# Two graph-convolution layers followed by two attention layers, batch by batch

A Trainium2 kernel in raw Bass, and a series of changes to it. Each change is traced through the code, then its result is given.

`graph_phase` writes its result to `x_mid`; `attention_phase` then runs `JOBS = 2 * B` jobs, one per attention layer and batch, each of `UNITS = 64` steps (8 heads by 8 query tiles). In a step the tensor engine issues `scores` for two units ahead, at most one block through `g_ps`, `transposes` of the current unit and `values` of an earlier group of four units. The vector engine masks scores and finishes blocks, the scalar engine does the exponentials, the copies into `ot_sb` and, shared with the vector engine, those into `PT`, the pool handles `move_v` and the `epilogue`, and the sync engine loads heads and loads and stores `xe`. Counting semaphores order the engines: `pt_done` counts copies into `PT` (plus one starting increment), `av_done` counts `values` calls, `g_free` counts freed blocks, and `xe_in`, `xe_biased`, `epi_done` and `x_stored` guard the three `xe` buffers.

## The inputs

The reference program's inputs, by name, type and shape:

~~~text
x: float32 [8, 1024, 256]
adj: float32 [1024, 1024]
L0_gnn_weight: float32 [256, 256]
L0_gnn_bias: float32 [256]
L1_gnn_weight: float32 [256, 256]
L1_gnn_bias: float32 [256]
L2_gnn_w_qkv: float32 [256, 768]
L2_gnn_w_proj: float32 [256, 256]
L2_gnn_b_proj: float32 [256]
L2_gnn_ln_gamma: float32 [256]
L2_gnn_ln_beta: float32 [256]
L3_gnn_Wq: float32 [256, 256]
L3_gnn_bq: float32 [256]
L3_gnn_Wk: float32 [256, 256]
L3_gnn_bk: float32 [256]
L3_gnn_Wv: float32 [256, 256]
L3_gnn_bv: float32 [256]
L3_gnn_Wo: float32 [256, 256]
L3_gnn_bo: float32 [256]
~~~

## The kernel

This version passes the check below. Parts that the changes do not touch are left out, as marked.

~~~python
from contextlib import ExitStack
import concourse.bass as bass
from concourse import mybir
F32 = mybir.dt.float32
F32R = mybir.dt.float32r
ALU = mybir.AluOpType
ACT = mybir.ActivationFunctionType
AX_X = mybir.AxisListType.X
P = 128
EPS = 1e-5
HEADS = 8
BIG = 3.0e38
def wait_apart(eng, begun, sem, value):
    value = value if isinstance(value, int) else eng.to_reg(value)
    eng.wait_ge(begun, 1)
    eng.wait_ge(sem, value)
def make_identity(nc, pool, ident, made):
    nc.gpsimd.memset(ident[:], 0.0).then_inc(made, 1)
    pool.wait_ge(made, 1)
    nc.gpsimd.affine_select(out=ident[:], in_=ident[:], compare_op=ALU.not_equal, fill=1.0, base=0,
                            pattern=[[-1, P]], channel_multiplier=1).then_inc(made, 1)
def graph_phase(nc, a, x_mid, mask):
    B, N, D = a["x"].shape
    NT, DC = N // P, D // P
    HALF = N // 2
    HT = HALF // P
    SLOTS = 4
    ROUNDS = B // SLOTS
    YG = 2 * DC
    with ExitStack() as ctx:
        def sb(name, shape, dt=F32):
            return ctx.enter_context(nc.sbuf_tensor("g_" + name, shape, dt))
        def sem(name):
            return ctx.enter_context(nc.semaphore("g_" + name))
# ... lines 35 to 58 left out
        ps = [ctx.enter_context(nc.psum_tensor(f"g_ps{i}", [P, 512], F32)) for i in range(8)]
# ... lines 60 to 86 left out
        AT = 2 * NT
        def job_of(m):
            return m % 4 // 2, 2 * (m // 4) + m % 2, m % 2
        def x_rows(dram, batch):
            return dram[batch].rearrange("(t p) d -> p t d", p=P)
# ... lines 92 to 111 left out
        @block.tensor
        def _(pe):
            mm = nc.tensor.matmul
            pe.wait_ge(made, 2)
            for n in range(AT):
                m, nh = n % NT, n // NT
                pe.wait_ge(adj_in[nh], 16 * HT)
                if n >= 8:
                    pe.wait_ge(at_free, n - 7)
                for i in range(HT):
                    last = nc.tensor.transpose(ps[n % 8][:, i * P:(i + 1) * P],
                                               mask[:, nh * HT + i, m * P:(m + 1) * P], ident[:])
                last.then_inc(at_mm, 1)
            def split_product(out, stat, mov, first, final):
                (s_hi, s_lo), (m_hi, m_lo) = stat, mov
                mm(out, s_hi, m_hi, start=first, stop=False)
                mm(out, s_hi, m_lo, start=False, stop=False)
                return mm(out, s_lo, m_hi, start=False, stop=final)
            def y_group(job, g, s):
                nh, c = g // DC, g % DC
                pe.wait_ge(y_free, 4 * job + g + 1)
                for m in range(NT):
                    stat = (h_hi[s][:, m, c * P:(c + 1) * P], h_lo[s][:, m, c * P:(c + 1) * P])
                    mov = (adjT_hi[:, m, nh * HALF:(nh + 1) * HALF], adjT_lo[:, m, nh * HALF:(nh + 1) * HALF])
                    last = split_product(y_ps[g][:], stat, mov, m == 0, m == NT - 1)
                last.then_inc(y_mm, 1)
            def w_blocks(job, layer, qs):
                for q in qs:
                    pe.wait_ge(y_free, 4 * job + DC * (q // 2 + 1) + 4)
                    pe.wait_ge(w_free, 4 * job + q + 1)
                    for i in range(2):
                        t = 2 * q + i
                        for c in range(DC):
                            stat = (yT_hi[:, c, t * P:(t + 1) * P], yT_lo[:, c, t * P:(t + 1) * P])
                            mov = (w_hi[:, layer, c, :], w_lo[:, layer, c, :])
                            last = split_product(w_ps[q][:, i * D:(i + 1) * D], stat, mov, c == 0, c == DC - 1)
                    last.then_inc(w_mm, 1)
            pe.wait_ge(at_free, AT)
            pe.wait_ge(w_split, 1)
            with pe.Fori(0, ROUNDS) as rnd:
                for m in range(8):
                    job = 8 * rnd + m
                    layer, _, s = job_of(m)
                    pe.wait_ge(h_done, job + 1)
                    y_group(job, 0, s)
                    if m > 0:
# ... lines 158 to 180 left out
        @block.gpsimd
        def _(pool):
            make_identity(nc, pool, ident, made)
            nc.gpsimd.memset(half_neg[:], -0.5).then_inc(made, 1)
            pool.wait_ge(made, 3)
            chain = 0
            for job in range(8 * ROUNDS):
                layer, s, _ = job_of(job % 8)
                pool.wait_ge(mv_done, job + 1)
                nc.gpsimd.tensor_scalar(var_eps[:], mv[:, :, 1], EPS, None, ALU.add).then_inc(ln_chain, 1)
                pool.wait_ge(ln_chain, chain + 1)
                nc.gpsimd.tensor_tensor(rstd[:], var_eps[:], half_neg[:], op=ALU.pow).then_inc(ln_chain, 1)
                if layer:
                    pool.wait_ge(ln_chain, chain + 2)
                    nc.gpsimd.tensor_tensor(rstd[:], rstd[:], deg_is[:], op=ALU.mult).then_inc(ln_chain, 1)
                chain += 2 + layer
                if job == 1:
                    pool.wait_ge(deg_done, NT)
                    nc.gpsimd.tensor_scalar(deg_floor[:], deg[:], 1e-30, None, ALU.max).then_inc(r_chain, 1)
                    nc.gpsimd.tensor_scalar(deg_pos[:], deg[:], 0.0, None, ALU.is_gt).then_inc(r_chain, 1)
                    pool.wait_ge(r_chain, 2)
                    nc.gpsimd.tensor_tensor(deg_is[:], deg_floor[:], half_neg[:], op=ALU.pow).then_inc(r_chain, 1)
                    pool.wait_ge(r_chain, 3)
                    nc.gpsimd.tensor_tensor(deg_is[:], deg_is[:], deg_pos[:], op=ALU.mult).then_inc(r_chain, 1)
                    pool.wait_ge(r_chain, 4)
                pool.wait_ge(hn_done, job + 1)
                if job == 0:
                    pool.wait_ge(w_in, 64)
                nc.gpsimd.tensor_tensor(x_sb[s][:], x_sb[s][:],
                                        bias[:, layer:layer + 1, :].to_broadcast([P, NT, D]), op=ALU.add).then_inc(xb_done, 1)
        @block.vector
        def _(dve):
            def rstd_steps(job):
                return 2 * (job + 1) + 2 * (job // 4) + max(0, job % 4 - 1)
            def ln_stats(job):
                layer, s, _ = job_of(job % 8)
                if layer == 0:
                    dve.wait_ge(x_in[s], 16 * (job // 8 + 1))
                else:
                    dve.wait_ge(w_free, 4 * job)
                for t in range(NT):
                    nc.vector.bn_stats(stats[:, t, :], x_sb[s][:, t, :]).then_inc(stat_done, 1)
                dve.wait_ge(stat_done, 8 * job + 8)
                for t in range(NT):
                    last = nc.vector.bn_aggr(mv[:, t, :], stats[:, t, :])
                last.then_inc(mv_done, 1)
# ... lines 227 to 244 left out
            def y_lo(job, g):
                nh, c = g // DC, g % DC
                dve.wait_ge(y_hi_done, 4 * job + g + 1)
                cols = slice(nh * HALF, (nh + 1) * HALF)
                nc.vector.tensor_tensor(yT_lo[:, c, cols], y_ps[g][:], yT_hi[:, c, cols].bitcast(F32),
                                        op=ALU.subtract).then_inc(y_free, 1)
            def add_out(job, qs):
                layer, s, _ = job_of(job % 8)
                dve.wait_ge(xb_done, job + 1)
                for q in qs:
                    dve.wait_ge(w_mm, 4 * job + q + 1)
                    for i in range(2):
                        t = 2 * q + i
                        last = nc.vector.scalar_tensor_tensor(
                            out=x_sb[s][:, t, :], in0=w_ps[q][:, i * D:(i + 1) * D],
                            scalar=deg_is[:, t:t + 1] if layer else 1.0, in1=x_sb[s][:, t, :],
                            op0=ALU.mult, op1=ALU.add)
                    last.then_inc(w_free, 1)
# ... lines 263 to 272 left out
            for t in range(NT):
                nc.vector.memset(spare[:, t:t + 1], 0.0).then_inc(y_free if t < 4 else w_free, 1)
            jobs = 8 * ROUNDS
            for job in range(jobs):
# ... lines 277 to 294 left out
UNITS = 64
EARLY = [(5, ("norm", 3)), (6, ("turn", 0)), (8, ("out", 0)), (9, ("turn", 1)), (11, ("out", 1)),
         (12, ("turn", 2)), (14, ("out", 2)), (15, ("turn", 3)), (17, ("out", 3))]
MID = [(18, ("qk", 1, 0, 0)), (20, ("qk", 1, 1, 0)), (21, ("norm", 0)), (22, ("qk", 1, 0, 1)),
       (24, ("qk", 1, 1, 1)), (37, ("norm", 1)), (53, ("norm", 2))]
NEXT = [(38, ("h", 0, 0)), (39, ("h", 0, 1)), (40, ("h", 1, 0)), (41, ("h", 1, 1)),
        (43, ("v", 0)), (45, ("v", 1)), (46, ("v", 2)), (48, ("v", 3)),
        (50, ("qk", 0, 0, 0)), (51, ("qk", 0, 1, 0)), (54, ("qk", 0, 0, 1)), (55, ("qk", 0, 1, 1))]
PER_JOB = len(EARLY) + len(MID) + len(NEXT)
def blocks_of(first, core, more):
    table = sorted((EARLY if not first else []) + (MID if core else []) + (NEXT if more else []))
    skip = len(EARLY) if first else 0
    return {step: (skip + i, what) for i, (step, what) in enumerate(table)}
def attention_phase(nc, a, x_mid, x_mid2, out, mask):
    B, N, D = a["x"].shape
    NT, DC = N // P, D // P
    HD = D // HEADS
    HALF = N // 2
    HT = HALF // P
    JOBS = 2 * B
    SCALE = float(HD) ** -0.5
    GH = P // HD
    RING = 4
    XE = 3
    with ExitStack() as ctx:
        def sb(name, shape, dt=F32):
            return ctx.enter_context(nc.sbuf_tensor("t_" + name, shape, dt))
        def sem(name):
            return ctx.enter_context(nc.semaphore("t_" + name))
        def pb(name, width):
            return ctx.enter_context(nc.psum_tensor("t_" + name, [P, width], F32))
# ... lines 326 to 341 left out
        T = [sb(f"T{i}", [P, N]) for i in range(RING)]
        PT = [sb(f"PT{i}", [P, 4, NT, P]) for i in range(2)]
# ... lines 344 to 365 left out
        g_ps = pb("g_ps", 512)
        made = sem("made")
        raw_in = [sem(f"raw_in{i}") for i in range(2)]
        bias_in = sem("bias_in")
# ... lines 370 to 386 left out
        tr_done = [sem(f"tr_done{i}") for i in range(2)]
        pt_done = [sem(f"pt_done{i}") for i in range(2)]
        av_done = sem("av_done")
        ot_done = sem("ot_done")
        rinv_done = sem("rinv_done")
# ... lines 392 to 405 left out
        FIRST_BLOCKS = len(NEXT)
        def block_at(job, k):
            return PER_JOB * job + FIRST_BLOCKS - len(EARLY) + k
        def jobs(eng, body):
            body(0, 0, None, 0)
            with eng.Fori(1, B - 1) as job:
                body(job, 0, 0, 0)
            body(B - 1, 0, 0, 1)
            body(B, 1, 0, 1)
            with eng.Fori(B + 1, JOBS - 1) as job:
                body(job, 1, 1, 1)
            body(JOBS - 1, 1, 1, None)
        def tail_block(k):
            return block_at(JOBS, k) - len(NEXT)
        def x_of(layer, batch):
            return (x_mid, x_mid2)[layer][batch]
        @block.sync
        def _(sp):
# ... lines 424 to 437 left out
            def load_head(job, h, slot_free, staged):
                s, rows = h % 2, slice((h % GH) * HD, (h % GH + 1) * HD)
                if slot_free is not None:
                    wait_apart(sp, raw_in[0], s_done, slot_free)
                if staged is not None:
                    sp.wait_ge(g_free, staged)
                for part in range(4):
                    dst = slice(part * HD, (part + 1) * HD)
                    sp.dma_start(q4[s][dst, :].bitcast(F32), (st_hi, st_lo)[part // 2][0][rows, :].bitcast(F32)).then_inc(head_in[s], 16)
                    sp.dma_start(k4[s][dst, :].bitcast(F32), (st_hi, st_lo)[part % 2][1][rows, :].bitcast(F32)).then_inc(head_in[s], 16)
            def load_xe(job, layer, p):
                batch = job - B * layer
                sp.dma_start(xe[p % XE][:], x_of(layer, batch)[2 * p * P:2 * (p + 1) * P, :]
                             .rearrange("(t p) d -> p t d", p=P)).then_inc(xe_in[p], 16)
            def store(job, layer, p, n):
                batch = job - B * layer
                if layer == 0:
                    wait_apart(sp, raw_in[0], epi_done, 4 * job + p + 1)
                else:
                    wait_apart(sp, raw_in[0], g_free, n + 1)
                sp.dma_start((x_mid2, out)[layer][batch, 2 * p * P:2 * (p + 1) * P, :]
                             .rearrange("(t p) d -> p t d", p=P), xe[p % XE][:]).then_inc(x_stored, 16)
            def after_store(job, p):
                wait_apart(sp, raw_in[0], x_stored, 16 * (4 * job + p + 1))
            def body(job, layer, before, after):
                table = blocks_of(before is None, True, after is not None)
                at = {what: block_at(job, k) for k, what in table.values()}
                if before is not None:
                    for p in range(XE):
                        load_xe(job - 1, before, p)
                if after is not None:
                    wait_apart(sp, raw_in[0], v_moved, job + 1)
                    sp.dma_start(xa[:], x_of(after, job + 1 - B * after).rearrange("(t p) d -> p t d", p=P)).then_inc(xa_in, 16)
                load_head(job, 2, UNITS * job + 8, None)
                if before is not None:
                    store(job - 1, before, 0, at[("out", 0)])
                    after_store(job - 1, 0)
                    load_xe(job - 1, before, 3)
                load_head(job, 3, UNITS * job + 16, None)
                if before is not None:
                    store(job - 1, before, 1, at[("out", 1)])
                    store(job - 1, before, 2, at[("out", 2)])
                    store(job - 1, before, 3, at[("out", 3)])
                for h in range(4, HEADS):
                    load_head(job, h, UNITS * job + 8 * (h - 1), at[("qk", 1, 1, 1)] + 1 if h == 4 else None)
                if before is not None:
                    after_store(job - 1, 3)
                if after is not None:
# ... lines 486 to 492 left out
            for p in range(XE):
                load_xe(JOBS - 1, 1, p)
            for p in range(4):
                store(JOBS - 1, 1, p, at[("out", p)])
                if p == 0:
                    after_store(JOBS - 1, p)
                    load_xe(JOBS - 1, 1, XE)
            after_store(JOBS - 1, 3)
        @block.tensor
        def _(pe):
            mm = nc.tensor.matmul
            def split_product(dst, stat, mov, first, final):
                (s_hi, s_lo), (m_hi, m_lo) = stat, mov
                mm(dst, s_hi, m_hi, start=first, stop=False)
                mm(dst, s_hi, m_lo, start=False, stop=False)
                return mm(dst, s_lo, m_hi, start=False, stop=final)
            def scores(job, u, wait):
                job, u = (job + 1, u - UNITS) if u >= UNITS else (job, u)
                h, qt = u // NT, u % NT
                if qt == 0:
                    pe.wait_ge(head_in[h % 2], 128 * (4 * job + h // 2 + 1))
                if wait is not None:
                    pe.wait_ge(t_done, wait)
                for half in range(2):
                    cols = slice(half * HALF, (half + 1) * HALF)
                    last = mm(s_ps[u % 2][:, cols], q4[h % 2][:, qt * P:(qt + 1) * P], k4[h % 2][:, cols],
                              start=True, stop=True)
                last.then_inc(s_done, 1)
            def transposes(job, u):
                pe.wait_ge(p_done, UNITS * job + u + 1)
                for half in range(2):
                    pe.wait_ge(pt_done[half], UNITS * job + u + 1)
                    for i in range(HT):
                        kt = half * HT + i
                        last = nc.tensor.transpose(pt_ps[half][:, i * P:(i + 1) * P],
                                                   T[u % RING][:, kt * P:(kt + 1) * P], ident[:])
                    last.then_inc(tr_done[half], 1)
            def values(job, u):
                gr = u // 4 - 1 if u >= 4 else UNITS // 4 - 1
                h, col = gr // 2, gr % 4
                if u % 4 == 0:
                    pe.wait_ge(pt_done[0], UNITS * job + u + 1)
                    pe.wait_ge(pt_done[1], UNITS * job + u + 1)
                    if gr == UNITS // 8:
                        pe.wait_ge(v_moved, job + 1)
                    if col == 0:
                        pair_no = 4 * job + gr // 4 if u >= 4 else 4 * job - 1
                        if not (isinstance(job, int) and pair_no == 0):
                            pe.wait_ge(ot_done, pair_no)
                for kt in range(2 * (u % 4), 2 * (u % 4) + 2):
                    for j in range(4):
                        last = mm(ot_ps[j * HD:(j + 1) * HD, col * P:(col + 1) * P],
                                  v_sb[:, kt, h * HD:(h + 1) * HD], PT[gr % 2][:, j, kt, :],
                                  start=kt == 0, stop=kt == NT - 1)
                last.then_inc(av_done, 1)
            def one_block(n, what, layer, job_of_h):
                if not (isinstance(n, int) and n == 0):
                    pe.wait_ge(g_free, n)
                kind = what[0]
                if kind == "norm":
                    for i in range(4):
                        last = nc.tensor.transpose(g_ps[:, i * P:(i + 1) * P], ot_sb[:, i * P:(i + 1) * P], ident[:])
                elif kind == "turn":
                    for i in range(4):
                        t, c = 2 * what[1] + i // DC, i % DC
                        last = nc.tensor.transpose(g_ps[:, i * P:(i + 1) * P], o_sb[:, t, c * P:(c + 1) * P], ident[:])
                elif kind == "out":
                    for i in range(2):
                        for c in range(DC):
                            at = slice((DC * i + c) * P, (DC * i + c + 1) * P)
                            cols = slice(3 * D, 4 * D)
                            last = split_product(g_ps[:, i * D:(i + 1) * D], (oT_hi[:, at], oT_lo[:, at]),
                                                 (w_hi[layer][:, c, cols], w_lo[layer][:, c, cols]), c == 0, c == DC - 1)
                elif kind == "h":
                    c, nh = what[1:]
                    pe.wait_ge(hn_done, 8 * job_of_h + 4 * nh + 4)
                    for i in range(HT):
                        last = nc.tensor.transpose(g_ps[:, i * P:(i + 1) * P],
                                                   xa[:, nh * HT + i, c * P:(c + 1) * P], ident[:])
                elif kind == "qk":
                    g, w, nh = what[1:]
                    cols, toks = slice(w * D + g * P, w * D + (g + 1) * P), slice(nh * HALF, (nh + 1) * HALF)
                    for c in range(DC):
                        last = split_product(g_ps[:], (w_hi[layer][:, c, cols], w_lo[layer][:, c, cols]),
                                             (hT_hi[:, c, toks], hT_lo[:, c, toks]), c == 0, c == DC - 1)
                else:
                    cols = slice(2 * D, 3 * D)
                    for i in range(2):
# ... lines 581 to 584 left out
                last.then_inc(g_mm, 1)
            def body(job, layer, before, after):
                table = blocks_of(before is None, True, after is not None)
                for u in range(UNITS):
                    if u + 2 < UNITS or after is not None:
                        scores(job, u + 2, UNITS * job + u + 1)
                    if u in table:
                        k, what = table[u]
                        lay = before if (u, what) in EARLY else after if (u, what) in NEXT else layer
                        if what[0] == "norm":
                            pe.wait_ge(ot_done, 4 * job + what[1] + 1 if what[1] < 3 else 4 * job)
                        one_block(block_at(job, k), what, lay, job + 1)
                    transposes(job, u)
                    if u >= 4 or before is not None:
                        values(job, u)
            pe.wait_ge(made, 3)
            for n, (_, what) in enumerate(NEXT):
                if n == 4:
                    pe.wait_ge(w_split, 1)
                one_block(n, what, 0, 0)
            pe.wait_ge(w_split, 2)
            scores(0, 0, None)
            scores(0, 1, None)
            jobs(pe, body)
            for u in range(4):
                values(JOBS, u)
            for k, what in blocks_of(False, False, False).values():
                if what[0] == "norm":
                    pe.wait_ge(ot_done, 4 * JOBS)
                one_block(tail_block(k), what, 1, None)
        @block.scalar
        def _(act):
            copy = nc.scalar.activation
            def hi_part(n, what, layer, job):
                kind = what[0]
                if kind == "h":
                    c, nh = what[1:]
                    act.wait_ge(g_mm, n + 1)
                    copy(hT_hi[:, c, nh * HALF:(nh + 1) * HALF], g_ps[:], ACT.Relu).then_inc(h_hi_done, 1)
                elif kind == "qk":
                    g, w, nh = what[1:]
                    if not (g == 0 and isinstance(job, int) and job == 0):
                        for s in range(2):
                            act.wait_ge(head_in[s], 128 * (4 * job + 2 * g))
                    act.wait_ge(g_mm, n + 1)
                    copy(st_hi[w][:, nh * HALF:(nh + 1) * HALF], g_ps[:], ACT.Identity,
                         bias=b_qk[:, layer, w, g:g + 1]).then_inc(qk_hi_done, 1)
                elif kind == "turn":
                    act.wait_ge(g_mm, n + 1)
                    copy(oT_hi[:], g_ps[:], ACT.Copy).then_inc(oT_hi_done, 1)
            def exp(job, u):
                job, u = (job + 1, u - UNITS) if u >= UNITS else (job, u)
                act.wait_ge(t_done, UNITS * job + u + 1)
                nc.scalar.activation(T[u % RING][:], T[u % RING][:], ACT.Exp, bias=low[:, u % RING:u % RING + 1],
                                     scale=-1.0, accum_out=rsum[:, u:u + 1]).then_inc(p_done, 1)
            def copy_pt(job, u, half):
                act.wait_ge(tr_done[half], UNITS * job + u + 1)
                copy(PT[u // 4 % 2][:, u % 4, half * HT:(half + 1) * HT, :],
                     pt_ps[half][:].rearrange("p (k q) -> p k q", k=HT), ACT.Copy).then_inc(pt_done[half], 1)
            def copy_ot(after):
                act.wait_ge(av_done, after)
                copy(ot_sb[:], ot_ps[:], ACT.Copy).then_inc(ot_done, 1)
            def weights_hi(layer):
                act.wait_ge(raw_in[layer], (32, 64)[layer])
                raw = PT[layer][:].rearrange("p a b c -> p (a b c)")[:, 0:2 * 4 * D].rearrange("p (c o) -> p c o", c=DC)
                copy(w_hi[layer][:, :, 0:D], raw[:, :, 0:D], ACT.Copy, scale=-SCALE).then_inc(w_hi_done, 1)
                copy(w_hi[layer][:, :, D:], raw[:, :, D:], ACT.Copy).then_inc(w_hi_done, 1)
            weights_hi(0)
            act.wait_ge(bias_done, 2)
            for n, (_, what) in enumerate(NEXT):
                hi_part(n, what, 0, 0)
                if n == 3:
                    weights_hi(1)
            exp(0, 0)
            def body(job, layer, before, after):
                table = blocks_of(before is None, True, after is not None)
                for u in range(UNITS):
                    if u % 16 == 4 and (u >= 20 or before is not None):
                        copy_ot(UNITS * job + u - 4)
                    if u + 1 < UNITS or after is not None:
                        exp(job, u + 1)
                    if u in table:
                        k, what = table[u]
                        in_next = (u, what) in NEXT
                        hi_part(block_at(job, k), what, after if in_next else layer, job + 1 if in_next else job)
                    copy_pt(job, u, 0)
                    if u % 4 == 3:
                        copy_pt(job, u, 1)
            jobs(act, body)
            copy_ot(UNITS * JOBS)
            for k, what in blocks_of(False, False, False).values():
                hi_part(tail_block(k), what, 1, None)
        @block.vector
        def _(dve):
            def masked(job, u, layer):
                job, u = (job + 1, u - UNITS) if u >= UNITS else (job, u)
                qt = u % NT
                if layer == 1 and isinstance(job, int) and job == B:
                    dve.wait_ge(mask3_done, qt + 1)
                wait_apart(dve, made, s_done, UNITS * job + u + 1)
                nc.vector.tensor_tensor_reduce(out=T[u % RING][:], in0=s_ps[u % 2][:], in1=mask[:, qt, :],
                                               scale=1.0, scalar=3.4e38, op0=ALU.add, op1=ALU.min,
                                               accum_out=low[:, u % RING:u % RING + 1]).then_inc(t_done, 1)
            def finish_block(n, what, layer, job):
                kind = what[0]
                if kind == "h":
                    c, nh = what[1:]
                    cols = slice(nh * HALF, (nh + 1) * HALF)
                    dve.wait_ge(h_hi_done, 4 * job + 2 * c + nh + 1)
                    nc.vector.scalar_tensor_tensor(out=hT_lo[:, c, cols], in0=g_ps[:], scalar=0.0,
                                                   in1=hT_hi[:, c, cols].bitcast(F32),
                                                   op0=ALU.max, op1=ALU.subtract).then_inc(g_free, 1)
                elif kind == "qk":
                    g, w, nh = what[1:]
# ... lines 699 to 703 left out
                elif kind == "v":
                    tiles = slice(2 * what[1], 2 * what[1] + 2)
                    dve.wait_ge(g_mm, n + 1)
                    for g, dst in enumerate((v_sb, xa)):
                        src = g_ps[:].rearrange("p (t d) -> p t d", t=2)[:, :, g * P:(g + 1) * P]
                        if layer == 0:
                            last = nc.vector.tensor_copy(dst[:, tiles, 0:P], src)
                        else:
                            last = nc.vector.tensor_tensor(dst[:, tiles, 0:P], src,
                                                           b_v[:, :, g * P:(g + 1) * P].to_broadcast([P, 2, P]),
# ... lines 714 to 729 left out
                elif layer == 0:
# ... lines 731 to 736 left out
                    for i in range(2):
                        nc.vector.bn_stats(stats2[b][:, i, :], proj[b][:, i, :]).then_inc(stat2_done, 1)
                    wait_apart(dve, made, stat2_done, 8 * job + 2 * p + 2)
                    for i in range(2):
                        last = nc.vector.bn_aggr(mv2[b][:, i, :], stats2[b][:, i, :])
                    last.then_inc(mv2_done, 1)
                else:
                    p = what[1]
                    dve.wait_ge(xe_biased, 4 * job + p + 1)
                    dve.wait_ge(g_mm, n + 1)
                    nc.vector.tensor_tensor(xe[p % XE][:], g_ps[:].rearrange("p (t d) -> p t d", t=2),
                                            xe[p % XE][:], op=ALU.add).then_inc(g_free, 1)
            def add_ln(job, p):
                b = p % 2
                dve.wait_ge(rstd2_done, 4 * job + p + 1)
                dve.wait_ge(proj_added, 4 * job + p + 1)
                for i in range(2):
                    nc.vector.scalar_tensor_tensor(out=proj[b][:, i, :], in0=proj[b][:, i, :], scalar=mv2[b][:, i, 0:1],
                                                   in1=gamma[:, 0, :], op0=ALU.subtract, op1=ALU.mult).then_inc(ln2_part, 1)
                dve.wait_ge(ln2_part, 8 * job + 2 * p + 2)
                for i in range(2):
                    last = nc.vector.scalar_tensor_tensor(out=xe[p % XE][:, i, :], in0=proj[b][:, i, :],
                                                          scalar=rstd2[b][:, i:i + 1], in1=xe[p % XE][:, i, :],
                                                          op0=ALU.mult, op1=ALU.add)
                last.then_inc(epi_done, 1)
            def copy_pt(job, u):
                dve.wait_ge(tr_done[1], UNITS * job + u + 1)
                nc.vector.tensor_copy(PT[u // 4 % 2][:, u % 4, HT:, :],
                                      pt_ps[1][:].rearrange("p (k q) -> p k q", k=HT)).then_inc(pt_done[1], 1)
            def ln_stats(job, t):
                if t == 0:
                    dve.wait_ge(xa_in, 16 * job + 16)
                nc.vector.bn_stats(stats[:, t, :], xa[:, t, :]).then_inc(stat_done, 1)
            def ln_mean(job):
                wait_apart(dve, made, stat_done, 8 * job + 8)
                for t in range(NT):
                    last = nc.vector.bn_aggr(mv[:, t, :], stats[:, t, :])
                last.then_inc(mv_done, 1)
            def norm(job, t):
                if t == 0:
                    wait_apart(dve, made, ln_chain, 2 * job + 2)
                nc.vector.tensor_scalar(xa[:, t, :], xa[:, t, :], mv[:, t, 0:1], rstd[:, t:t + 1],
                                        ALU.subtract, ALU.mult).then_inc(hn_done, 1)
            def weights_lo(layer):
                raw = PT[layer][:].rearrange("p a b c -> p (a b c)")[:, 0:2 * 4 * D].rearrange("p (c o) -> p c o", c=DC)
                dve.wait_ge(w_hi_done, 2 * layer + 2)
                nc.vector.scalar_tensor_tensor(out=w_lo[layer][:, :, 0:D], in0=raw[:, :, 0:D], scalar=-SCALE,
                                               in1=w_hi[layer][:, :, 0:D].bitcast(F32), op0=ALU.mult, op1=ALU.subtract)
                nc.vector.tensor_tensor(w_lo[layer][:, :, D:], raw[:, :, D:], w_hi[layer][:, :, D:].bitcast(F32),
                                        op=ALU.subtract).then_inc(w_split, 1)
# ... lines 787 to 789 left out
            weights_lo(0)
            for t in range(NT):
                norm(0, t)
            dve.wait_ge(bias_done, 2)
            for n, (_, what) in enumerate(NEXT):
                finish_block(n, what, 0, 0)
                if n == 7:
                    weights_lo(1)
            for half in range(2):
                nc.vector.memset(spare[:, half:half + 1], 0.0).then_inc(pt_done[half], 1)
            masked(0, 0, 0)
            masked(0, 1, 0)
            def body(job, layer, before, after):
                table = blocks_of(before is None, True, after is not None)
                for u in range(UNITS):
                    if u + 2 < UNITS or after is not None:
                        masked(job, u + 2, layer if u + 2 < UNITS else after)
                    if u in table:
                        k, what = table[u]
                        early, in_next = (u, what) in EARLY, (u, what) in NEXT
                        finish_block(block_at(job, k), what, before if early else after if in_next else layer,
                                     job - 1 if early else job + 1 if in_next else job)
                    if u % 4 != 3:
                        copy_pt(job, u)
                    if before == 0 and (u - 2, ("out", (u - 10) // 3)) in EARLY:
                        add_ln(job - 1, (u - 10) // 3)
                    if after is not None:
                        if 25 <= u < 25 + NT:
                            ln_stats(job + 1, u - 25)
                        if u == 25 + NT:
                            ln_mean(job + 1)
                        if 34 <= u < 38:
                            norm(job + 1, 2 * (u - 34))
                            norm(job + 1, 2 * (u - 34) + 1)
            jobs(dve, body)
            for k, what in blocks_of(False, False, False).values():
                finish_block(tail_block(k), what, 1, JOBS - 1)
        @block.gpsimd
        def _(pool):
            make_identity(nc, pool, ident, made)
            nc.gpsimd.memset(half_neg[:], -0.5).then_inc(made, 1)
            nc.gpsimd.memset(b_qk[:, 0], 0.0).then_inc(bias_done, 1)
            pool.wait_ge(bias_in, 144)
            nc.gpsimd.tensor_scalar(b_qk[:, 1, 0, :], b_qk[:, 1, 0, :], -SCALE, None, ALU.mult).then_inc(bias_done, 1)
            pool.wait_ge(made, 3)
            def row_scale(job):
                wait_apart(pool, made, mv_done, job + 1)
                nc.gpsimd.tensor_scalar(var_eps[:], mv[:, :, 1], EPS, None, ALU.add).then_inc(ln_chain, 1)
                pool.wait_ge(ln_chain, 2 * job + 1)
                nc.gpsimd.tensor_tensor(rstd[:], var_eps[:], half_neg[:], op=ALU.pow).then_inc(ln_chain, 1)
            def move_v(job):
                wait_apart(pool, made, g_free, FIRST_BLOCKS if isinstance(job, int) and job == 0 else block_at(job, 0))
                if not (isinstance(job, int) and job == 0):
                    wait_apart(pool, made, av_done, UNITS * job)
                nc.gpsimd.tensor_copy(v_sb[:, :, P:2 * P], xa[:, :, 0:P]).then_inc(v_moved, 1)
            def bias_xe(job, layer, p):
                pool.wait_ge(xe_in[p], 16 * (job + 1))
                nc.gpsimd.tensor_tensor(xe[p % XE][:], xe[p % XE][:], (beta, b_out[1])[layer][:].to_broadcast([P, 2, D]),
                                        op=ALU.add).then_inc(xe_biased, 1)
            def add_proj(job, p):
                b = p % 2
                wait_apart(pool, made, mv2_done, 4 * job + p + 1)
                nc.gpsimd.tensor_scalar(var2[:], mv2[b][:, :, 1], EPS, None, ALU.add).then_inc(var2_done, 1)
                pool.wait_ge(var2_done, 4 * job + p + 1)
                nc.gpsimd.tensor_tensor(rstd2[b][:], var2[:], half_neg[:, 0:2], op=ALU.pow).then_inc(rstd2_done, 1)
                pool.wait_ge(xe_biased, 4 * job + p + 1)
                nc.gpsimd.tensor_tensor(xe[p % XE][:], xe[p % XE][:], proj[b][:], op=ALU.add).then_inc(proj_added, 1)
            def epilogue(job, layer):
                for p in range(XE):
                    bias_xe(job, layer, p)
                for p in range(4):
                    if layer == 0:
                        add_proj(job, p)
                    if p == 2:
                        bias_xe(job, layer, XE)
            def mask3():
                for t in range(NT):
                    pool.wait_ge(t_done, UNITS * (B - 1) + UNITS - NT + t + 1)
                    pool.dma_start(mask[:, t, :], a["adj"][t * P:(t + 1) * P, :]).then_inc(mask_in[t], 16)
                for t in range(NT):
                    pool.wait_ge(mask_in[t], 16)
                    nc.gpsimd.tensor_scalar(mask[:, t, :], mask[:, t, :], 1.0, -1.0e9, ALU.subtract, ALU.mult)\
                        .then_inc(mask3_done, 1)
            row_scale(0)
            def body(job, layer, before, after):
                move_v(job)
                if before is not None:
                    epilogue(job - 1, before)
                if after is not None:
                    row_scale(job + 1)
                if layer != after and after is not None:
                    mask3()
            jobs(pool, body)
            epilogue(JOBS - 1, 1)
def build_program(nc, a, out):
    N = a["adj"].shape[0]
    B, _, D = a["x"].shape
    x_mid = nc.dram_tensor("x_after_graph_layers", (B, N, D), F32, kind="Internal").ap()
    x_mid2 = nc.dram_tensor("x_after_layer_2", (B, N, D), F32, kind="Internal").ap()
    with nc.sbuf_tensor("mask", [P, N // P, N], F32) as mask:
        graph_phase(nc, a, x_mid, mask)
        attention_phase(nc, a, x_mid, x_mid2, out, mask)
_INS = ["x", "adj", "L0_gnn_weight", "L0_gnn_bias", "L1_gnn_weight", "L1_gnn_bias", "L2_gnn_w_qkv",
        "L2_gnn_w_proj", "L2_gnn_b_proj", "L2_gnn_ln_gamma", "L2_gnn_ln_beta", "L3_gnn_Wq", "L3_gnn_bq",
        "L3_gnn_Wk", "L3_gnn_bk", "L3_gnn_Wv", "L3_gnn_bv", "L3_gnn_Wo", "L3_gnn_bo"]
def kernel(**inputs):
# ... lines 896 to 901 left out
    for name in _INS:
        arr = _np.ascontiguousarray(inputs[name])
        arrays["in_" + name] = arr
        aps[name] = nc.dram_tensor("in_" + name, arr.shape, _mybir.dt.from_np(arr.dtype), kind="ExternalInput").ap()
    out = nc.dram_tensor("out", inputs["x"].shape, _mybir.dt.float32, kind="ExternalOutput").ap()
    build_program(nc, aps, out)
    r = _run(nc, [arrays], core_ids=[0])
    return r.results[0]["out"]
~~~

## The check

Each version is built for the chip and then run in the instruction-level simulator with its race detector on. The run must end, and the outputs must be finite and agree with the reference within bounds. A version can fail by a data race (a PSUM bank conflict among them), a semaphore race, a deadlock, NaN or inf, wrong values, a read of memory that it has not written, or a refusal by the build. The simulator fills memory that was never written with NaN and refuses most reads of bytes that still belong to an earlier tile.

## Change 1, to the kernel above

~~~diff
--- before.py
+++ after.py
@@ -528,18 +528,20 @@
                                                    T[u % RING][:, kt * P:(kt + 1) * P], ident[:])
                     last.then_inc(tr_done[half], 1)
             def values(job, u):
+                if u % 2 == 0:
+                    return
                 gr = u // 4 - 1 if u >= 4 else UNITS // 4 - 1
                 h, col = gr // 2, gr % 4
-                if u % 4 == 0:
-                    pe.wait_ge(pt_done[0], UNITS * job + u + 1)
-                    pe.wait_ge(pt_done[1], UNITS * job + u + 1)
+                if u % 4 == 1:
+                    pe.wait_ge(pt_done[0], UNITS * job + u)
+                    pe.wait_ge(pt_done[1], UNITS * job + u)
                     if gr == UNITS // 8:
                         pe.wait_ge(v_moved, job + 1)
                     if col == 0:
                         pair_no = 4 * job + gr // 4 if u >= 4 else 4 * job - 1
                         if not (isinstance(job, int) and pair_no == 0):
                             pe.wait_ge(ot_done, pair_no)
-                for kt in range(2 * (u % 4), 2 * (u % 4) + 2):
+                for kt in range(NT // 2 * (u % 4 // 2), NT // 2 * (u % 4 // 2 + 1)):
                     for j in range(4):
                         last = mm(ot_ps[j * HD:(j + 1) * HD, col * P:(col + 1) * P],
                                   v_sb[:, kt, h * HD:(h + 1) * HD], PT[gr % 2][:, j, kt, :],
@@ -660,7 +662,7 @@
                 table = blocks_of(before is None, True, after is not None)
                 for u in range(UNITS):
                     if u % 16 == 4 and (u >= 20 or before is not None):
-                        copy_ot(UNITS * job + u - 4)
+                        copy_ot((UNITS * job + u - 4) // 2 if isinstance(job, int) else UNITS // 2 * job + (u - 4) // 2)
                     if u + 1 < UNITS or after is not None:
                         exp(job, u + 1)
                     if u in table:
@@ -671,7 +673,7 @@
                     if u % 4 == 3:
                         copy_pt(job, u, 1)
             jobs(act, body)
-            copy_ot(UNITS * JOBS)
+            copy_ot(UNITS // 2 * JOBS)
             for k, what in blocks_of(False, False, False).values():
                 hi_part(tail_block(k), what, 1, None)
         @block.vector
@@ -840,7 +842,7 @@
             def move_v(job):
                 wait_apart(pool, made, g_free, FIRST_BLOCKS if isinstance(job, int) and job == 0 else block_at(job, 0))
                 if not (isinstance(job, int) and job == 0):
-                    wait_apart(pool, made, av_done, UNITS * job)
+                    wait_apart(pool, made, av_done, UNITS // 2 * job)
                 nc.gpsimd.tensor_copy(v_sb[:, :, P:2 * P], xa[:, :, 0:P]).then_inc(v_moved, 1)
             def bias_xe(job, layer, p):
                 pool.wait_ge(xe_in[p], 16 * (job + 1))
@@ -860,7 +862,7 @@
                 for p in range(4):
                     if layer == 0:
                         add_proj(job, p)
-                    if p == 2:
+                    if p == 0:
                         bias_xe(job, layer, XE)
             def mask3():
                 for t in range(NT):
~~~

The change issues the `values` matmuls only at odd `u`, four `kt` at a time, rescales the `av_done` thresholds in `copy_ot` and `move_v`, and calls `bias_xe(job, layer, XE)` after `p == 0`. Two things are to be checked: whether each rescaled `av_done` threshold covers every read of `v_sb` and write of `ot_ps` it guards, and whether `xe_in[3]` can arrive before `add_proj(job, 1)` runs.

`av_done` now rises at `u % 4 == 1` (kt 0 to 3) and `u % 4 == 3` (kt 4 to 7). The first job starts at u = 4 and gives 30, each later job 32, the tail 2. So 32*job is reached at u = 3 of that job, when gr 15 of the job before has read `v_sb`; `move_v` waits for exactly that. `copy_ot` at u = 4, 20, 36, 52 asks 32*job + (u - 4)/2, every call through u - 1, and the tail asks 32*JOBS, the total.

The `pt_done` wait sits one step later, so `UNITS * job + u` is the same number. The `ot_done` wait still precedes column 0 of `ot_ps`. The last read of a `PT` buffer stays at `u % 4 == 3`, ahead of the `transposes` that release its next copy.

`load_xe(job - 1, before, 3)` follows the store of p = 0. That store needs `epi_done` from `add_ln` of p = 0, fed by `add_proj(job, 0)`, or in layer 1 the first `out` block, fed by `bias_xe` of p = 0. The pool issues both earlier, so `xe_in[3]` arrives.

Verdict: it passes the check.

Result: the version passed the check.

## Change 2, to the kernel above

~~~diff
--- before.py
+++ after.py
@@ -531,8 +531,8 @@
                 gr = u // 4 - 1 if u >= 4 else UNITS // 4 - 1
                 h, col = gr // 2, gr % 4
                 if u % 4 == 0:
-                    pe.wait_ge(pt_done[0], UNITS * job + u + 1)
-                    pe.wait_ge(pt_done[1], UNITS * job + u + 1)
+                    pe.wait_ge(pt_done[0], UNITS * job + u)
+                    pe.wait_ge(pt_done[1], UNITS * job + u)
                     if gr == UNITS // 8:
                         pe.wait_ge(v_moved, job + 1)
                     if col == 0:
@@ -860,7 +860,7 @@
                 for p in range(4):
                     if layer == 0:
                         add_proj(job, p)
-                    if p == 2:
+                    if p == 0:
                         bias_xe(job, layer, XE)
             def mask3():
                 for t in range(NT):
~~~

The change lowers both `pt_done` thresholds in `values` by one and moves the call `bias_xe(job, layer, XE)` from after `p == 2` to after `p == 0`. Two things are to be checked: whether every `values` call, those after `jobs(pe, body)` included, is ordered behind the last copy into the `PT` it reads, and whether `xe_in[3]` can arrive before `add_proj(job, 1)` runs.

`pt_done[half]` starts at 1 from the memset on `spare` and gains 1 per unit, so a group ending at unit u - 1 is complete at UNITS*job + u + 1. Inside `body`, `transposes(job, u)` runs just before `values(job, u)` and waits for that very number on both halves, so the lowered wait loses nothing there.

After `jobs(pe, body)`, `values(JOBS, u)` runs with no `transposes`. At u = 0 it asks 64*JOBS, which the transposes of unit 63 had already awaited; unit 63's own copies bring 64*JOBS + 1. With gr = 15 and col = 3, neither `v_moved` nor `ot_done` is awaited. At kt = 0 the matmuls for j = 0, 1, 2 read counted slots, but j = 3 reads `PT[1][:, 3, 0, :]`, which the scalar engine's `copy_pt(job, 63, 0)` may still be writing.

`xe_in[3]` follows the store of p = 0, which waits on the pool for nothing later than `add_proj(job, 0)` or, in layer 1, `bias_xe` of p = 0, both issued earlier. The tail read of `PT[1]` is a race.

Verdict: it fails with a data race.

Result: the version failed with a data race.

~~~text
RaceCondition: Single-core race (core 0)
READ(t_PT1) without proper synchronization with prior op WRITE(t_PT1) which is Activation instruction #2711, but this READ is only synchronized with Activation instructions through #2710.
Prior Instruction I-16509 : ACT Activation wait:S[t_tr_done0]>=1024 out=[dt.float32@t_PT1_set+3072:[[4096, 128], [1, 512]]] in=[dt.float32@t_pt_ps0_set:[[512, 128], [1, 512]], 0, 1, 0] func=ActivationFunctionType.Copy  update:S[t_pt_done0]++1
Current Instruction I-13976 :  PE Matmult out=[dt.float32@t_ot_ps_set+49536:[[512, 32], [1, 128]]] in=[dt.float32@t_PT1_set+3072:[[4096, 128], [1, 128]], dt.float32@t_v_set+224:[[2048, 128], [1, 32]]] start_tensor_calc=True stop_tensor_calc=False tile_size=(128, 32) tile_position=(0, 96) 
~~~

## Change 3, to the kernel above

~~~diff
--- before.py
+++ after.py
@@ -860,7 +860,7 @@
                 for p in range(4):
                     if layer == 0:
                         add_proj(job, p)
-                    if p == 2:
+                    if p == 0:
                         bias_xe(job, layer, XE)
             def mask3():
                 for t in range(NT):
~~~

The change moves the call `bias_xe(job, layer, XE)` in `epilogue` from after the `p == 2` iteration to after the `p == 0` iteration. Two things are to be checked: whether the store and reload of `xe[0]` that raise `xe_in[3]` can finish without `add_proj(job, 1)` or anything behind it, and whether the `xe_biased` counts awaited in `add_proj` and `finish_block` still name the intended `p`.

On the sync queue `load_xe(job - 1, before, 3)` stands behind `store` and `after_store` of p = 0. In layer 0 that store waits for `epi_done` from `add_ln` of p = 0, at step 10 on the vector engine, ahead of the `("out", 1)` block at step 11. `add_ln` needs `rstd2_done` and `proj_added` at 4*job + 1, both raised in `add_proj(job, 0)`. In layer 1 the store waits for `g_free` of the first `out` block, whose add needs `xe_biased` at 4*job + 1. The `v_moved` wait ahead of these comes from `move_v`, before `epilogue`. The tail reloads when `p == 0`. Every pool instruction needed precedes the new wait, so it is released.

The bias calls still run in the order p = 0, 1, 2, 3, four increments per job, so 4*job + p + 1 still means that the rows of p have their bias. `add_proj(job, 1)` finds 4*job + 4, above its 4*job + 2. The early call writes `xe[0]`, while p = 1 and 2 use `xe[1]` and `xe[2]`.

Verdict: it passes the check.

Result: the version passed the check.
